# A change to a kernel

A Trainium2 kernel in Tile for eight cores. Each change is traced through the code before it is run; then its result is given, and at the end why.

## The inputs

From the reference program:

~~~python
kernel_name = 'mk_sandwich_d1_jaxref_r4_0ccf14'
_drawn_inputs = setup_float32
def setup_float32(seed: int=0):
    np.random.seed(seed)
    _w = jnp.asarray
    def _L0_attn_setup():
        import jax, jax.numpy as jnp
        import numpy as np
        HIDDEN = 256
        NUM_HEAD = 16
        HEAD_DIM = HIDDEN // NUM_HEAD
        B, S = (2, 512)
        key = jax.random.key(0)
        ks = jax.random.split(key, 9)
        std = 1.0 / np.sqrt(HIDDEN)
        x = jax.random.normal(ks[0], (B, S, HIDDEN), dtype=jnp.float32)
        Wq = jax.random.normal(ks[1], (HIDDEN, HIDDEN), dtype=jnp.float32) * std
        Wk = jax.random.normal(ks[2], (HIDDEN, HIDDEN), dtype=jnp.float32) * std
        Wv = jax.random.normal(ks[3], (HIDDEN, HIDDEN), dtype=jnp.float32) * std
        Wo = jax.random.normal(ks[4], (HIDDEN, HIDDEN), dtype=jnp.float32) * std
        bq = jax.random.normal(ks[5], (HIDDEN,), dtype=jnp.float32) * std
        bk = jax.random.normal(ks[6], (HIDDEN,), dtype=jnp.float32) * std
        bv = jax.random.normal(ks[7], (HIDDEN,), dtype=jnp.float32) * std
        bo = jax.random.normal(ks[8], (HIDDEN,), dtype=jnp.float32) * std
        return {'x': x, 'Wq': Wq, 'bq': bq, 'Wk': Wk, 'bk': bk, 'Wv': Wv, 'bv': bv, 'Wo': Wo, 'bo': bo}
    _L0_attn_in = _L0_attn_setup()
    def _L0_ffn_setup():
        import jax, jax.numpy as jnp
        import numpy as np
        HIDDEN = 256
        INTER = 1024
        key = jax.random.key(0)
        k1, k2, k3, k4, k5 = jax.random.split(key, 5)
        hidden_states = jax.random.normal(k1, (4, 512, HIDDEN), dtype=jnp.float32)
        W1 = jax.random.normal(k2, (HIDDEN, INTER), dtype=jnp.float32) * (1.0 / np.sqrt(HIDDEN))
        b1 = jax.random.normal(k3, (INTER,), dtype=jnp.float32) * 0.02
        W2 = jax.random.normal(k4, (INTER, HIDDEN), dtype=jnp.float32) * (1.0 / np.sqrt(INTER))
        b2 = jax.random.normal(k5, (HIDDEN,), dtype=jnp.float32) * 0.02
        return {'hidden_states': hidden_states, 'W1': W1, 'b1': b1, 'W2': W2, 'b2': b2}
    _L0_ffn_in = _L0_ffn_setup()
    _d = {'L0_attn_x': _L0_attn_in['x'], 'L0_attn_Wq': _L0_attn_in['Wq'], 'L0_attn_bq': _L0_attn_in['bq'], 'L0_attn_Wk': _L0_attn_in['Wk'], 'L0_attn_bk': _L0_attn_in['bk'], 'L0_attn_Wv': _L0_attn_in['Wv'], 'L0_attn_bv': _L0_attn_in['bv'], 'L0_attn_Wo': _L0_attn_in['Wo'], 'L0_attn_bo': _L0_attn_in['bo'], 'L0_ffn_W1': _L0_ffn_in['W1'], 'L0_ffn_b1': _L0_ffn_in['b1'], 'L0_ffn_W2': _L0_ffn_in['W2'], 'L0_ffn_b2': _L0_ffn_in['b2']}
    _x0 = _d['L0_attn_x']
    _d['L0_attn_x'] = jax.random.normal(jax.random.fold_in(jax.random.key(0), 1), (1, 4096, 256), dtype=_x0.dtype)
    del _x0
    return _d
def setup_float32(seed=0):
    import zlib
    import numpy as np
    out = dict(_drawn_inputs(seed))
    spreads = {}
    factors = {'L0_attn_bk': 8.0, 'L0_ffn_b1': 4.787, 'L0_ffn_b2': 3.454}
    for name, (base, spread) in spreads.items():
        noise = np.random.default_rng([zlib.crc32(name.encode()), seed]).standard_normal(out[name].shape)
        drawn = base * np.exp(spread * noise) if base else spread * noise
        out[name] = jnp.asarray(drawn.astype(out[name].dtype))
    for name, factor in factors.items():
        out[name] = (out[name] * factor).astype(out[name].dtype)
    return out
def setup_inputs():
    return {k: jnp.asarray(v).astype(jnp.bfloat16) for k, v in setup_float32(0).items()}
~~~

## The kernel

This version passes the check below. Lines that stand in the diff are not repeated here, as marked.

~~~python
import numpy as np
import concourse.bass as bass
import concourse.tile as tile
from concourse import mybir
BF = mybir.dt.bfloat16
# ... lines 6 to 13 stand in the diff
    return {}
def _consts():
    import ml_dtypes
    ident = np.eye(128, dtype=np.float32).astype(ml_dtypes.bfloat16)
    p = np.arange(128)
    par = np.stack([(p // 16) % 2 == 0, (p // 16) % 2 == 1], 1).astype(np.float32).astype(ml_dtypes.bfloat16)
    di = np.arange(16)
    mask = np.stack([(8 * di[None, :] + r >= p[:, None]) for r in range(8)], 0)
    mask = mask.transpose(1, 0, 2).astype(np.float32).astype(ml_dtypes.bfloat16)
    return ident, par, mask
DIAG = [
    [(0, 0), (1, 0)],
    [(0, 1), (1, 1), (0, 6)],
    [(0, 2), (1, 2), (0, 4)],
# ... lines 28 to 33 stand in the diff
    out = outs[0]
    ident_np, par_np, mask_np = _consts()
    ident_d = nc.inline_tensor(ident_np, name="c_ident")
    par_d = nc.inline_tensor(par_np, name="c_par")
    mask_d = nc.inline_tensor(mask_np, name="c_mask")
    from contextlib import ExitStack
# ... lines 40 to 292 stand in the diff
                        nc.tensor.matmul(pf[:, m, :], lhsT=w1[:, k, mm * 128:(mm + 1) * 128],
# ... lines 294 to 319 stand in the diff
~~~

## The check

Each version is built for the chip and then run in the instruction-level simulator with its race detector on. The run must end, and the outputs must be finite and agree with the reference within bounds. A version can fail by a data race, a semaphore race, a deadlock, NaN or inf, wrong values, a read of memory that it has not written, or a refusal by the build. The simulator fills memory that was never written with NaN and refuses most reads of bytes that still belong to an earlier tile. Tile gives a tile its slot at its first write; tiles of one tag take their slots in the order in which the code first writes them, while other ready work may be reordered; a deadlock over slots is found when the kernel is built.

## Change 1, to the kernel above

~~~diff
--- before.py
+++ after.py
@@ -6,8 +6,8 @@
 F32 = mybir.dt.float32
 ALU = mybir.AluOpType
 ACTF = mybir.ActivationFunctionType
-N_CORES = 8
 NCH = 4
+ORDER = [3, 0, 1, 2]
 EPS = 1e-5
 GROUPS = [list(range(8))]
 def input_shard_spec():
@@ -28,6 +28,23 @@
     [(0, 3), (1, 3), (0, 5), (1, 5)],
 ]
 DIAG_HALF = [(1, 4), (1, 6), (0, 7), (1, 7)]
+def make_sets(c):
+    banks = []
+    for t in range(8 * c):
+        for j in range(4):
+            banks.append((j, [(0, t, 0, 128), (1, t, 0, 128)], 512))
+    for row in DIAG + [DIAG_HALF]:
+        for j in range(4):
+            us = [(b, 8 * c + e, 16 * e, 128 - 16 * e) for b, e in row]
+            banks.append((j, us, sum(2 * u[3] for u in us)))
+    sets, cur = [], []
+    for bk_ in banks:
+        if len(cur) == 3 or (cur and cur[0][2] != bk_[2]):
+            sets.append(cur)
+            cur = []
+        cur.append(bk_)
+    sets.append(cur)
+    return sets
 def kernel(tc, ins, outs):
     nc = tc.nc
     x = ins["L0_attn_x"]
@@ -40,253 +57,387 @@
     with ExitStack() as st:
         cp = st.enter_context(tc.sbuf_pool(name="cp", bufs=1))
         wp = st.enter_context(tc.sbuf_pool(name="wp", bufs=2))
-        pp = st.enter_context(tc.sbuf_pool(name="pp", bufs=6))
+        pp = st.enter_context(tc.sbuf_pool(name="pp", bufs=8))
         ps = st.enter_context(tc.psum_pool(name="ps", bufs=1))
-        pid = nc.sync.partition_id()
+        st.enter_context(tc.manual_schedule())
         xf = x[0]
         xk_v = xf.rearrange("(g i p) d -> g p i d", i=4, p=128)
         xq_v = xf.rearrange("(c p r) d -> c p r d", p=128, r=8)
         xk = [cp.tile([128, 4, 256], BF, name=f"xk{g}") for g in range(8)]
         xq = cp.tile([128, NCH, 256], BF, name="xq")
-        nc.sync.dma_start(out=xk[0][:], in_=xk_v[0])
-        for c in range(NCH):
-            nc.sync.dma_start(out=xq[:, c, :].unsqueeze(1), in_=xq_v[c, :, bass.ds(pid, 1), :])
         ident = cp.tile([128, 128], BF, name="ident")
-        nc.scalar.dma_start(out=ident[:], in_=ident_d[:])
         wk = cp.tile([128, 2, 256], BF, name="wk")
         wq = cp.tile([128, 2, 256], BF, name="wq")
         wv = cp.tile([128, 2, 256], BF, name="wv")
-        nc.scalar.dma_start(out=wk[:], in_=ins["L0_attn_Wk"].rearrange("(k p) n -> p k n", p=128))
-        nc.scalar.dma_start(out=wq[:], in_=ins["L0_attn_Wq"].rearrange("(k p) n -> p k n", p=128))
-        nc.scalar.dma_start(out=wv[:], in_=ins["L0_attn_Wv"].rearrange("(k p) n -> p k n", p=128))
         bk = cp.tile([128, 2], BF, name="bk")
         bq = cp.tile([128, 2], BF, name="bq")
+        par = cp.tile([128, 2], BF, name="par")
+        bvB = cp.tile([128, 256], BF, name="bvB")
+        mask = cp.tile([128, 16], BF, name="mask")
+        pidA = nc.scalar.partition_id()
+        nc.sync.dma_start(out=xk[0][:], in_=xk_v[0])
+        c0 = ORDER[0]
+        nc.scalar.dma_start(out=xq[:, c0, :].unsqueeze(1), in_=xq_v[c0, :, bass.ds(pidA, 1), :])
+        nc.sync.dma_start(out=ident[:], in_=ident_d[:])
+        nc.sync.dma_start(out=wk[:], in_=ins["L0_attn_Wk"].rearrange("(k p) n -> p k n", p=128))
+        nc.scalar.dma_start(out=wq[:], in_=ins["L0_attn_Wq"].rearrange("(k p) n -> p k n", p=128))
         nc.sync.dma_start(out=bk[:], in_=ins["L0_attn_bk"].rearrange("(b p) -> p b", p=128))
         nc.sync.dma_start(out=bq[:], in_=ins["L0_attn_bq"].rearrange("(b p) -> p b", p=128))
-        par = cp.tile([128, 2], BF, name="par")
         nc.sync.dma_start(out=par[:], in_=par_d[:])
+        nc.sync.dma_start(out=wv[:], in_=ins["L0_attn_Wv"].rearrange("(k p) n -> p k n", p=128))
         nc.sync.dma_start(out=xk[1][:], in_=xk_v[1])
-        bvB = cp.tile([128, 256], BF, name="bvB")
-        nc.scalar.dma_start(out=bvB[:], in_=ins["L0_attn_bv"][:].partition_broadcast(128))
-        mask = cp.tile([128, 16], BF, name="mask")
-        nc.sync.dma_start(out=mask[:].unsqueeze(1), in_=mask_d[:, bass.ds(pid, 1), :])
+        nc.sync.dma_start(out=bvB[:], in_=ins["L0_attn_bv"][:].partition_broadcast(128))
         for g in range(2, 8):
             nc.sync.dma_start(out=xk[g][:], in_=xk_v[g])
+        pid = nc.sync.partition_id()
+        nc.sync.dma_start(out=mask[:].unsqueeze(1), in_=mask_d[:, bass.ds(pid, 1), :])
+        for c in ORDER[1:]:
+            nc.sync.dma_start(out=xq[:, c, :].unsqueeze(1), in_=xq_v[c, :, bass.ds(pid, 1), :])
+        epsT = cp.tile([128, 1], F32, name="epsT")
+        nc.gpsimd.memset(epsT[:], EPS)
         neghalf = cp.tile([128, 8], F32, name="neghalf")
         nc.gpsimd.memset(neghalf[:], -0.5)
         V = [cp.tile([128, 4, 16, 32], BF, name=f"V{g}") for g in range(8)]
         KT = [cp.tile([128, 2, 512], BF, name=f"KT{g}") for g in range(8)]
+        bqz = cp.tile([128, 2, 2], BF, name="bqz")
         for g in range(2):
             nc.gpsimd.memset(V[g][:, :, :, 16:32], 1.0)
+        nc.gpsimd.tensor_tensor(out=bqz[:], in0=bq[:].unsqueeze(2).to_broadcast([128, 2, 2]),
+                                in1=par[:].unsqueeze(1).to_broadcast([128, 2, 2]), op=ALU.mult)
+        parf = cp.tile([128, 2], F32, name="parf")
+        bqzf = cp.tile([128, 2, 2], F32, name="bqzf")
+        nc.gpsimd.tensor_copy(parf[:], par[:])
+        nc.gpsimd.tensor_copy(bqzf[:], bqz[:])
         wo = cp.tile([128, 4, 256], BF, name="wo")
-        nc.gpsimd.memset(wo[:], 0.0)
-        wo_v = ins["L0_attn_Wo"].rearrange("(b j q d) n -> j b d q n", b=2, j=4, q=2)
-        for j in range(4):
-            for b in range(2):
-                nc.sync.dma_start(out=wo[32 * j:32 * j + 16, 2 * b:2 * b + 2, :], in_=wo_v[j, b])
-        nc.sync.dma_start(out=wo[16:17, 0, :], in_=ins["L0_attn_bo"][:].unsqueeze(0))
         w1 = cp.tile([128, 2, 1024], BF, name="w1")
-        nc.sync.dma_start(out=w1[:], in_=ins["L0_ffn_W1"].rearrange("(k p) n -> p k n", p=128))
         w2 = cp.tile([128, 8, 256], BF, name="w2")
-        nc.sync.dma_start(out=w2[:], in_=ins["L0_ffn_W2"].rearrange("(k p) n -> p k n", p=128))
         ones0 = cp.tile([128, 128], BF, name="ones0")
-        nc.gpsimd.memset(ones0[:], 0.0)
-        nc.gpsimd.memset(ones0[0:1, :], 1.0)
         b1p = cp.tile([128, 1024], BF, name="b1p")
         b2p = cp.tile([128, 256], BF, name="b2p")
-        nc.gpsimd.memset(b1p[:], 0.0)
-        nc.gpsimd.memset(b2p[:], 0.0)
-        nc.sync.dma_start(out=b1p[0:1, :], in_=ins["L0_ffn_b1"][:].unsqueeze(0))
-        nc.sync.dma_start(out=b2p[0:1, :], in_=ins["L0_ffn_b2"][:].unsqueeze(0))
-        for g in range(2, 8):
-            nc.gpsimd.memset(V[g][:, :, :, 16:32], 1.0)
-        def ln_stats(srcs, n):
-            stt = wp.tile([128, n, 6], F32, tag=f"st{n}")
-            mv = wp.tile([128, n, 2], F32, tag=f"mv{n}")
-            rs = wp.tile([128, n], F32, tag=f"rs{n}")
-            for i in range(n):
-                nc.vector.bn_stats(stt[:, i, :], srcs[i])
-            for i in range(n):
-                nc.vector.bn_aggr(mv[:, i, :], stt[:, i, :])
-            nc.gpsimd.tensor_scalar(out=rs[:], in0=mv[:, :, 1], scalar1=EPS, scalar2=None, op0=ALU.add)
-            nc.gpsimd.tensor_tensor(out=rs[:], in0=rs[:], in1=neghalf[:, 0:n], op=ALU.pow)
-            return mv, rs
-        def bank(tag):
-            if tag == "s":
-                t = ps.tile([128, 3, 512], F32, tag="s", bufs=2, name="sbank")
-                return t[:, 0, :]
-            t = ps.tile([128, 512], F32, tag="m", bufs=1, name="mbank")
-            return t[:]
-        def norm_T(src, n, tag):
-            mv, rs = ln_stats([src[:, i, :] for i in range(n)], n)
-            xn = wp.tile([128, n, 256], BF, tag=f"xn{n}")
-            for i in range(n):
-                nc.vector.tensor_scalar(out=xn[:, i, :], in0=src[:, i, :], scalar1=mv[:, i, 0:1],
-                                        scalar2=rs[:, i:i + 1], op0=ALU.subtract, op1=ALU.mult)
-            pt = bank(tag).bitcast(BF)[:, 0:2 * n * 128].rearrange("p (k f) -> p k f", k=2)
+        def late_loads():
+            for g in range(2, 8):
+                nc.gpsimd.memset(V[g][:, :, :, 16:32], 1.0)
+            nc.gpsimd.memset(wo[:], 0.0)
+            nc.gpsimd.memset(ones0[:], 0.0)
+            nc.gpsimd.memset(ones0[0:1, :], 1.0)
+            nc.gpsimd.memset(b1p[:], 0.0)
+            nc.gpsimd.memset(b2p[:], 0.0)
+            wo_v = ins["L0_attn_Wo"].rearrange("(b j q d) n -> j b d q n", b=2, j=4, q=2)
+            for j in range(4):
+                for b in range(2):
+                    nc.sync.dma_start(out=wo[32 * j:32 * j + 16, 2 * b:2 * b + 2, :], in_=wo_v[j, b])
+            nc.sync.dma_start(out=wo[16:17, 0, :], in_=ins["L0_attn_bo"][:].unsqueeze(0))
+            nc.sync.dma_start(out=w1[:], in_=ins["L0_ffn_W1"].rearrange("(k p) n -> p k n", p=128))
+            nc.sync.dma_start(out=w2[:], in_=ins["L0_ffn_W2"].rearrange("(k p) n -> p k n", p=128))
+            nc.sync.dma_start(out=b1p[0:1, :], in_=ins["L0_ffn_b1"][:].unsqueeze(0))
+            nc.sync.dma_start(out=b2p[0:1, :], in_=ins["L0_ffn_b2"][:].unsqueeze(0))
+        def rstd(mv, n, eng, tag):
+            rs = wp.tile([128, n], F32, tag="rs" + tag, name="rs")
+            if eng == "act":
+                nc.scalar.activation(rs[:], mv[:, :, 1], ACTF.Ln, bias=epsT[:])
+                nc.scalar.activation(rs[:], rs[:], ACTF.Exp, scale=-0.5)
+            else:
+                nc.gpsimd.tensor_scalar(out=rs[:], in0=mv[:, :, 1], scalar1=EPS, scalar2=None, op0=ALU.add)
+                nc.gpsimd.tensor_tensor(out=rs[:], in0=rs[:], in1=neghalf[:, 0:n], op=ALU.pow)
+            return rs
+        def stats(src, mv, i):
+            stt = wp.tile([128, 6], F32, tag="stt", bufs=8, name="stt")
+            nc.vector.bn_stats(stt[:], src)
+            nc.vector.bn_aggr(mv[:, i, :], stt[:])
+        def norm(out_, src, mv, rs, i):
+            nc.vector.tensor_scalar(out=out_, in0=src, scalar1=mv[:, i, 0:1], scalar2=rs[:, i:i + 1],
+                                    op0=ALU.subtract, op1=ALU.mult)
+        def mbank():
+            return ps.tile([128, 512], F32, tag="m", bufs=1, name="mbank")
+        def transposes(dst, xn, n):
             for i in range(n):
                 for k in range(2):
-                    nc.tensor.transpose(pt[:, k, i * 128:(i + 1) * 128],
+                    nc.tensor.transpose(dst[:, k, i * 128:(i + 1) * 128],
                                         xn[:, i, k * 128:(k + 1) * 128], ident[:])
-            xT = wp.tile([128, 2, n * 128], BF, tag=f"xT{n}")
-            return pt, xT
-        def produce(g, tag, act=False):
-            pt, xT = norm_T(xk[g], 4, tag)
-            (nc.scalar.copy if act else nc.vector.tensor_copy)(xT[:], pt)
+        def vproj(pv, xT, i):
+            for k in range(2):
+                nc.tensor.matmul(pv, lhsT=xT[:, k, i * 128:(i + 1) * 128], rhs=wv[:, k, :],
+                                 start=(k == 0), stop=(k == 1))
+        def vevac(g, t0, n, pv):
+            nc.vector.tensor_tensor(
+                out=V[g][:, t0:t0 + n, :, 0:16],
+                in0=pv.rearrange("p i (h d) -> p i h d", d=16),
+                in1=bvB[:].rearrange("p (h d) -> p h d", d=16).unsqueeze(1).to_broadcast([128, n, 16, 16]),
+                op=ALU.add)
+        readyK, readyV = set(), set()
+        xns = {}
+        def prep_stats(g):
+            mv = wp.tile([128, 4, 2], F32, tag="mvk", name="mvk")
+            return mv
+        def produce_gen(g):
+            xn = xns.pop(g)
+            nxt = g + 1 < 8
+            pt = mbank()[:].bitcast(BF).rearrange("p (k f) -> p k f", k=2)
+            transposes(pt, xn, 4)
+            xT = wp.tile([128, 2, 512], BF, tag="xT", name="xT")
+            nc.vector.tensor_copy(xT[:], pt)
+            yield
+            if nxt:
+                mv = wp.tile([128, 4, 2], F32, tag="mvk", name="mvk")
+                xn2 = wp.tile([128, 4, 256], BF, tag="xn", name="xn")
             for b in range(2):
-                pk = bank(tag)
+                pk = mbank()
                 for k in range(2):
-                    nc.tensor.matmul(pk, lhsT=wk[:, k, b * 128:(b + 1) * 128], rhs=xT[:, k, :],
+                    nc.tensor.matmul(pk[:], lhsT=wk[:, k, b * 128:(b + 1) * 128], rhs=xT[:, k, :],
                                      start=(k == 0), stop=(k == 1))
-                if act:
-                    nc.scalar.activation(KT[g][:, b, :], pk, ACTF.Identity, bias=bk[:, b:b + 1])
-                else:
-                    nc.vector.tensor_scalar(out=KT[g][:, b, :], in0=pk, scalar1=bk[:, b:b + 1],
-                                            scalar2=None, op0=ALU.add)
+                nc.vector.tensor_scalar(out=KT[g][:, b, :], in0=pk[:], scalar1=bk[:, b:b + 1],
+                                        scalar2=None, op0=ALU.add)
+                if nxt:
+                    for i in (2 * b, 2 * b + 1):
+                        stats(xk[g + 1][:, i, :], mv, i)
+                    if b == 1:
+                        rs = rstd(mv, 4, "pool", "k")
+                if b == 1:
+                    readyK.update(range(4 * g, 4 * g + 4))
+                yield
             for h in range(2):
-                pv = bank(tag).rearrange("p (i n) -> p i n", i=2)
+                pv = mbank()[:].rearrange("p (i n) -> p i n", i=2)
                 for i in range(2):
-                    t = 2 * h + i
-                    for k in range(2):
-                        nc.tensor.matmul(pv[:, i, :], lhsT=xT[:, k, t * 128:(t + 1) * 128],
-                                         rhs=wv[:, k, :], start=(k == 0), stop=(k == 1))
-                nc.vector.tensor_tensor(
-                    out=V[g][:, 2 * h:2 * h + 2, :, 0:16],
-                    in0=pv.rearrange("p i (h d) -> p i h d", d=16),
-                    in1=bvB[:].rearrange("p (h d) -> p h d", d=16).unsqueeze(1).to_broadcast([128, 2, 16, 16]),
-                    op=ALU.add)
-        Qz = cp.tile([128, 2, 2, 512], BF, name="Qz")
-        pt, xT = norm_T(xq, 4, "s")
-        nc.scalar.copy(xT[:], pt)
+                    vproj(pv[:, i, :], xT, 2 * h + i)
+                vevac(g, 2 * h, 2, pv)
+                readyV.update((4 * g + 2 * h, 4 * g + 2 * h + 1))
+                if nxt:
+                    for i in (2 * h, 2 * h + 1):
+                        norm(xn2[:, i, :], xk[g + 1][:, i, :], mv, rs, i)
+                if h == 1 and nxt:
+                    xns[g + 1] = xn2
+                yield
+        Qz = {c: cp.tile([128, 2, 2, 128], BF, name=f"Qz{c}") for c in range(NCH)}
+        def qprep_gen():
+            cs = ORDER[1:]
+            mv = wp.tile([128, 3, 2], F32, tag="mvq", name="mvq")
+            xn = wp.tile([128, 3, 256], BF, tag="xnq", bufs=1, name="xnq")
+            for i, c in enumerate(cs):
+                stats(xq[:, c, :], mv, i)
+            rs = rstd(mv, 3, "pool", "q")
+            yield
+            for i, c in enumerate(cs):
+                norm(xn[:, i, :], xq[:, c, :], mv, rs, i)
+            yield
+            pt = mbank()[:].bitcast(BF)[:, 0:768].rearrange("p (k f) -> p k f", k=2)
+            transposes(pt, xn, 3)
+            xT = wp.tile([128, 2, 384], BF, tag="xTq", bufs=1, name="xTq")
+            nc.vector.tensor_copy(xT[:], pt)
+            yield
+            for b in range(2):
+                pq = mbank()
+                for k in range(2):
+                    nc.tensor.matmul(pq[:, 0:384], lhsT=wq[:, k, b * 128:(b + 1) * 128], rhs=xT[:, k, :],
+                                     start=(k == 0), stop=(k == 1))
+                for i, c in enumerate(cs):
+                    for q in range(2):
+                        nc.vector.tensor_scalar(out=Qz[c][:, b, q, :], in0=pq[:, i * 128:(i + 1) * 128],
+                                                scalar1=parf[:, q:q + 1], scalar2=bqzf[:, b, q:q + 1],
+                                                op0=ALU.mult, op1=ALU.add)
+                yield
+                yield
+            readyQ.update(cs)
+        readyQ = set()
+        mvA = wp.tile([128, 2, 2], F32, tag="mvA", bufs=1, name="mvA")
+        mvB = wp.tile([128, 3, 2], F32, tag="mvB", bufs=1, name="mvB")
+        xnA = wp.tile([128, 2, 256], BF, tag="xnA", bufs=1, name="xnA")
+        xnB = wp.tile([128, 3, 256], BF, tag="xnB", bufs=1, name="xnB")
+        stats(xk[0][:, 0, :], mvA, 0)
+        stats(xq[:, c0, :], mvA, 1)
+        rsA = rstd(mvA, 2, "act", "A")
+        for i in range(2):
+            stats(xk[0][:, 1 + i, :], mvB, i)
+        norm(xnA[:, 0, :], xk[0][:, 0, :], mvA, rsA, 0)
+        norm(xnA[:, 1, :], xq[:, c0, :], mvA, rsA, 1)
+        stats(xk[0][:, 3, :], mvB, 2)
+        rsB = rstd(mvB, 3, "act", "B")
+        SA = ps.tile([128, 3, 512], F32, tag="s", bufs=2, name="SA")
+        SB = ps.tile([128, 3, 512], F32, tag="s", bufs=2, name="SB")
+        ptA = SA[:, 0, :].bitcast(BF)[:, 0:512].rearrange("p (k f) -> p k f", k=2)
+        transposes(ptA, xnA, 2)
+        xTA = wp.tile([128, 2, 256], BF, tag="xTA", bufs=1, name="xTA")
+        nc.scalar.copy(xTA[:, 0, :], ptA[:, 0, :])
+        nc.vector.tensor_copy(xTA[:, 1, :], ptA[:, 1, :])
+        pkA = SA[:, 1, 0:256].rearrange("p (b f) -> p b f", b=2)
+        pqA = SA[:, 2, 0:256].rearrange("p (b f) -> p b f", b=2)
         for b in range(2):
-            pq = bank("s")
             for k in range(2):
-                nc.tensor.matmul(pq, lhsT=wq[:, k, b * 128:(b + 1) * 128], rhs=xT[:, k, :],
+                nc.tensor.matmul(pkA[:, b, :], lhsT=wk[:, k, b * 128:(b + 1) * 128], rhs=xTA[:, k, 0:128],
                                  start=(k == 0), stop=(k == 1))
+            for k in range(2):
+                nc.tensor.matmul(pqA[:, b, :], lhsT=wq[:, k, b * 128:(b + 1) * 128], rhs=xTA[:, k, 128:256],
+                                 start=(k == 0), stop=(k == 1))
+        for b in range(2):
+            nc.scalar.activation(KT[0][:, b, 0:128], pkA[:, b, :], ACTF.Identity, bias=bk[:, b:b + 1])
+        for b in range(2):
             for q in range(2):
-                nc.vector.tensor_scalar(out=Qz[:, b, q, :], in0=pq, scalar1=bq[:, b:b + 1],
-                                        scalar2=par[:, q:q + 1], op0=ALU.add, op1=ALU.mult)
-        produce(0, "s", act=True)
-        produce(1, "s", act=True)
-        Y = [cp.tile([128, 256], BF, name=f"Y{c}") for c in range(NCH)]
-        every = [cp.tile([128, 8, 256], BF, name=f"E{c}") for c in range(NCH)]
-        def attention(c):
-            OT = ps.tile([128, 4, 128], F32, tag="o", bufs=1, name="OT")
-            banks = []
-            for t in range(8 * c):
-                for j in range(4):
-                    banks.append((j, [(0, t, 0, 128), (1, t, 0, 128)], 512))
-            for row in DIAG + [DIAG_HALF]:
-                for j in range(4):
-                    us = [(b, 8 * c + e, 16 * e, 128 - 16 * e) for b, e in row]
-                    banks.append((j, us, sum(2 * u[3] for u in us)))
-            sets, cur = [], []
-            for bk_ in banks:
-                if len(cur) == 3 or (cur and cur[0][2] != bk_[2]):
-                    sets.append(cur)
-                    cur = []
-                cur.append(bk_)
-            sets.append(cur)
-            started = set()
-            def scores(s):
-                S = ps.tile([128, 3, 512], F32, tag="s", bufs=2, name="S")
-                offs = [0] * len(s)
-                nu = max(len(us) for _, us, _ in s)
-                for k in range(nu):
+                nc.vector.tensor_scalar(out=Qz[c0][:, b, q, :], in0=pqA[:, b, :], scalar1=parf[:, q:q + 1],
+                                        scalar2=bqzf[:, b, q:q + 1], op0=ALU.mult, op1=ALU.add)
+        readyK.add(0)
+        readyQ.add(c0)
+        for i in range(3):
+            norm(xnB[:, i, :], xk[0][:, 1 + i, :], mvB, rsB, i)
+        def prologue_B():
+            ptB = SB[:, 0, :].bitcast(BF)[:, 0:768].rearrange("p (k f) -> p k f", k=2)
+            transposes(ptB, xnB, 3)
+            xTB = wp.tile([128, 2, 384], BF, tag="xTB", bufs=1, name="xTB")
+            nc.scalar.copy(xTB[:, 0, :], ptB[:, 0, :])
+            nc.vector.tensor_copy(xTB[:, 1, :], ptB[:, 1, :])
+            for b in range(2):
+                for k in range(2):
+                    nc.tensor.matmul(SB[:, 1 + b, 0:384], lhsT=wk[:, k, b * 128:(b + 1) * 128],
+                                     rhs=xTB[:, k, :], start=(k == 0), stop=(k == 1))
+            nc.scalar.activation(KT[0][:, 0, 128:512], SB[:, 1, 0:384], ACTF.Identity, bias=bk[:, 0:1])
+            nc.vector.tensor_scalar(out=KT[0][:, 1, 128:512], in0=SB[:, 2, 0:384], scalar1=bk[:, 1:2],
+                                    scalar2=None, op0=ALU.add)
+            readyK.update((1, 2, 3))
+            return xTB
+        def boot_gen(xTB):
+            pv = mbank()[:].rearrange("p (i n) -> p i n", i=2)
+            vproj(pv[:, 0, :], xTA, 0)
+            vproj(pv[:, 1, :], xTB, 0)
+            vevac(0, 0, 2, pv)
+            readyV.update((0, 1))
+            mv = wp.tile([128, 4, 2], F32, tag="mvk", name="mvk")
+            xn2 = wp.tile([128, 4, 256], BF, tag="xn", name="xn")
+            for i in range(4):
+                stats(xk[1][:, i, :], mv, i)
+            rs = rstd(mv, 4, "pool", "k")
+            yield
+            pv = mbank()[:].rearrange("p (i n) -> p i n", i=2)
+            for i in range(2):
+                vproj(pv[:, i, :], xTB, 1 + i)
+            vevac(0, 2, 2, pv)
+            readyV.update((2, 3))
+            for i in range(4):
+                norm(xn2[:, i, :], xk[1][:, i, :], mv, rs, i)
+            xns[1] = xn2
+            yield
+        def background():
+            for g in range(1, 8):
+                yield from produce_gen(g)
+                if g == 1:
+                    late_loads()
+            yield from qprep_gen()
+        def scores(c, s):
+            S = ps.tile([128, 3, 512], F32, tag="s", bufs=2, name="S")
+            offs = [0] * len(s)
+            nu = max(len(us) for _, us, _ in s)
+            assert c in readyQ
+            for k in range(nu):
+                for i, (j, us, _) in enumerate(s):
+                    if k >= len(us):
+                        continue
+                    b, t, q0, w = us[k]
+                    assert t in readyK, t
+                    g, ti = divmod(t, 4)
+                    r = slice(32 * j, 32 * j + 32)
+                    nc.tensor.matmul(
+                        S[:, i, offs[i]:offs[i] + 2 * w],
+                        lhsT=KT[g][r, b, ti * 128:(ti + 1) * 128],
+                        rhs=Qz[c][r, b, :, q0:q0 + w],
+                        start=True, stop=True, tile_position=(32 * j, 0))
+                    offs[i] += 2 * w
+            return S
+        def exps(c, s, S):
+            w = s[0][2]
+            P = pp.tile([128, 3, 512], BF, tag="P", name="P")
+            nc.scalar.activation(P[:, 0:len(s), 0:w], S[:, 0:len(s), 0:w], ACTF.Exp, scale=0.25)
+            i = 0
+            while i < len(s):
+                us = s[i][1]
+                n = 1
+                while i + n < len(s) and s[i + n][1] == us:
+                    n += 1
+                off = 0
+                runs = []
+                for b, t, q0, w_ in us:
+                    if t < 8 * c:
+                        off += 2 * w_
+                        continue
+                    if runs and runs[-1][2] == w_:
+                        runs[-1][1] += 2
+                    else:
+                        runs.append([off, 2, w_])
+                    off += 2 * w_
+                for o, cnt, w_ in runs:
+                    ap = P[:, i:i + n, o:o + cnt * w_].rearrange("p n (m w) -> p n m w", w=w_)[:, :, :, 0:16]
+                    nc.gpsimd.tensor_tensor(
+                        out=ap, in0=ap,
+                        in1=mask[:].unsqueeze(1).unsqueeze(1).to_broadcast([128, n, cnt, 16]),
+                        op=ALU.mult)
+                i += n
+            return P
+        OTs, started = {}, set()
+        def pv_mm(c, s, P, last):
+            if c not in OTs:
+                OTs[c] = ps.tile([128, 4, 128], F32, tag="o", bufs=1, name="OT")
+            OT = OTs[c]
+            offs = [0] * len(s)
+            nu = max(len(us) for _, us, _ in s)
+            for k in range(nu):
+                for q in range(2):
                     for i, (j, us, _) in enumerate(s):
                         if k >= len(us):
                             continue
                         b, t, q0, w = us[k]
+                        assert t in readyV, t
                         g, ti = divmod(t, 4)
-                        r = slice(32 * j, 32 * j + 32)
+                        head = 8 * b + 2 * j + q
                         nc.tensor.matmul(
-                            S[:, i, offs[i]:offs[i] + 2 * w],
-                            lhsT=KT[g][r, b, ti * 128:(ti + 1) * 128],
-                            rhs=Qz[r, b, :, c * 128 + q0:c * 128 + q0 + w],
-                            start=True, stop=True, tile_position=(32 * j, 0))
-                        offs[i] += 2 * w
-                return S
-            def exps(s, S):
-                w = s[0][2]
-                P = pp.tile([128, 3, 512], BF, tag="P", name="P")
-                nc.scalar.activation(P[:, 0:len(s), 0:w], S[:, 0:len(s), 0:w], ACTF.Exp, scale=0.25)
-                i = 0
-                while i < len(s):
-                    us = s[i][1]
-                    n = 1
-                    while i + n < len(s) and s[i + n][1] == us:
-                        n += 1
-                    off = 0
-                    runs = []
-                    for b, t, q0, w_ in us:
-                        if t < 8 * c:
-                            off += 2 * w_
-                            continue
-                        if runs and runs[-1][2] == w_:
-                            runs[-1][1] += 2
-                        else:
-                            runs.append([off, 2, w_])
-                        off += 2 * w_
-                    for o, cnt, w_ in runs:
-                        ap = P[:, i:i + n, o:o + cnt * w_].rearrange("p n (m w) -> p n m w", w=w_)[:, :, :, 0:16]
-                        nc.gpsimd.tensor_tensor(
-                            out=ap, in0=ap,
-                            in1=mask[:].unsqueeze(1).unsqueeze(1).to_broadcast([128, n, cnt, 16]),
-                            op=ALU.mult)
-                    i += n
-                return P
-            def pv(s, P, last):
-                offs = [0] * len(s)
-                nu = max(len(us) for _, us, _ in s)
-                for k in range(nu):
-                    for q in range(2):
-                        for i, (j, us, _) in enumerate(s):
-                            if k >= len(us):
-                                continue
-                            b, t, q0, w = us[k]
-                            g, ti = divmod(t, 4)
-                            head = 8 * b + 2 * j + q
-                            nc.tensor.matmul(
-                                OT[32 * j:32 * j + 32, 2 * b + q, q0:q0 + w],
-                                lhsT=V[g][:, ti, head, :],
-                                rhs=P[:, i, offs[i] + q * w:offs[i] + (q + 1) * w],
-                                start=(j not in started), stop=(last),
-                                tile_position=(0, 32 * j), skip_group_check=True)
-                            started.add(j)
-                    for i, (j, us, _) in enumerate(s):
-                        if k < len(us):
-                            offs[i] += 2 * us[k][3]
-            prev = None
-            for n, s in enumerate(sets):
-                S = scores(s)
-                if prev is not None:
-                    pv(*prev, False)
-                P = exps(s, S)
-                prev = (s, P)
-            pv(*prev, True)
-            return OT
-        def epilogue(c, OT, tail):
-            tg = "s" if tail else "m"
-            sh = wp.tile([128, 512], F32, tag="sh")
+                            OT[32 * j:32 * j + 32, 2 * b + q, q0:q0 + w],
+                            lhsT=V[g][:, ti, head, :],
+                            rhs=P[:, i, offs[i] + q * w:offs[i] + (q + 1) * w],
+                            start=((c, j) not in started), stop=(last),
+                            tile_position=(0, 32 * j), skip_group_check=True)
+                        started.add((c, j))
+                for i, (j, us, _) in enumerate(s):
+                    if k < len(us):
+                        offs[i] += 2 * us[k][3]
+        Y = [cp.tile([128, 256], BF, name=f"Y{c}") for c in range(NCH)]
+        every = [cp.tile([128, 8, 256], BF, name=f"E{c}") for c in range(NCH)]
+        def front(c, OT):
+            sh = wp.tile([128, 512], F32, tag="sh", name="sh")
             OTf = OT[:].rearrange("p g q -> p (g q)")
+            On = wp.tile([128, 4, 128], BF, tag="On", name="On")
             nc.vector.stream_shuffle(out=sh[:], in_=OTf, mask=[16 + (i % 16) for i in range(32)])
             nc.vector.reciprocal(sh[:], sh[:])
-            On = wp.tile([128, 4, 128], BF, tag="On")
             nc.vector.tensor_tensor(out=On[:].rearrange("p g q -> p (g q)"), in0=OTf, in1=sh[:], op=ALU.mult)
-            pa = bank(tg)[:, 0:256]
+            return On
+        def epilogue_gen(c, On, tail):
+            eng = "act" if tail else "pool"
+            def bank():
+                if tail:
+                    return ps.tile([128, 3, 512], F32, tag="s", bufs=2, name="sbank")[:, 0, :]
+                return mbank()[:]
+            yield
+            yield
+            pa = bank()[:, 0:256]
             for g in range(4):
                 nc.tensor.matmul(pa, lhsT=On[:, g, :], rhs=wo[:, g, :], start=(g == 0), stop=(g == 3))
-            mv, rs = ln_stats([pa], 1)
-            t1 = wp.tile([128, 256], F32, tag="t1")
-            nc.vector.tensor_scalar(out=t1[:], in0=pa, scalar1=mv[:, 0, 0:1], scalar2=rs[:, 0:1],
-                                    op0=ALU.subtract, op1=ALU.mult)
-            x1 = wp.tile([128, 1, 256], F32, tag="x1")
-            nc.vector.tensor_tensor(out=x1[:, 0, :], in0=t1[:], in1=xq[:, c, :], op=ALU.add)
-            pt, hT = norm_T(x1, 1, tg)
+            mv = wp.tile([128, 1, 2], F32, tag="mve", name="mve")
+            stats(pa, mv, 0)
+            rs = rstd(mv, 1, eng, "e")
+            t1 = wp.tile([128, 256], F32, tag="t1", name="t1")
+            norm(t1[:], pa, mv, rs, 0)
+            x1 = wp.tile([128, 256], F32, tag="x1", name="x1")
+            nc.vector.tensor_tensor(out=x1[:], in0=t1[:], in1=xq[:, c, :], op=ALU.add)
+            mv = wp.tile([128, 1, 2], F32, tag="mve", name="mve")
+            stats(x1[:], mv, 0)
+            rs = rstd(mv, 1, eng, "e")
+            hn = wp.tile([128, 1, 256], BF, tag="hn", name="hn")
+            norm(hn[:, 0, :], x1[:], mv, rs, 0)
+            for _ in range(4):
+                yield
+            pt = bank().bitcast(BF)[:, 0:256].rearrange("p (k f) -> p k f", k=2)
+            transposes(pt, hn, 1)
+            hT = wp.tile([128, 2, 128], BF, tag="hT", name="hT")
             nc.vector.tensor_copy(hT[:], pt)
-            a1 = wp.tile([128, 8, 128], BF, tag="a1")
+            yield
+            yield
+            a1 = wp.tile([128, 8, 128], BF, tag="a1", name="a1")
             for h in range(2):
-                pf = bank(tg).rearrange("p (m q) -> p m q", q=128)
+                pf = bank().rearrange("p (m q) -> p m q", q=128)
                 for m in range(4):
                     mm = 4 * h + m
                     for k in range(2):
@@ -294,26 +445,69 @@
                                          rhs=hT[:, k, :], start=(k == 0), stop=False)
                     nc.tensor.matmul(pf[:, m, :], lhsT=b1p[:, mm * 128:(mm + 1) * 128], rhs=ones0[:],
                                      start=False, stop=True)
-                nc.vector.tensor_scalar(out=a1[:, 4 * h:4 * h + 4, :], in0=pf, scalar1=0.0, scalar2=None,
-                                        op0=ALU.max)
-            pg = bank(tg)[:, 0:256]
+                    if m == 1:
+                        yield
+                if tail and h == 1:
+                    nc.scalar.activation(a1[:, 4 * h:4 * h + 4, :], pf, ACTF.Relu)
+                else:
+                    nc.vector.tensor_scalar(out=a1[:, 4 * h:4 * h + 4, :], in0=pf, scalar1=0.0, scalar2=None,
+                                            op0=ALU.max)
+                yield
+            pg = bank()[:, 0:256]
             for m in range(8):
                 nc.tensor.matmul(pg, lhsT=a1[:, m, :], rhs=w2[:, m, :], start=(m == 0), stop=False)
+                if m == 3:
+                    yield
             nc.tensor.matmul(pg, lhsT=ones0[:], rhs=b2p[:], start=False, stop=True)
-            mv, rs = ln_stats([pg], 1)
-            t2 = wp.tile([128, 256], F32, tag="t1")
-            nc.vector.tensor_scalar(out=t2[:], in0=pg, scalar1=mv[:, 0, 0:1], scalar2=rs[:, 0:1],
-                                    op0=ALU.subtract, op1=ALU.mult)
-            nc.vector.tensor_tensor(out=Y[c][:], in0=t2[:], in1=x1[:, 0, :], op=ALU.add)
+            mv = wp.tile([128, 1, 2], F32, tag="mve", name="mve")
+            stats(pg, mv, 0)
+            rs = rstd(mv, 1, eng, "e")
+            t2 = wp.tile([128, 256], F32, tag="t1", name="t2")
+            norm(t2[:], pg, mv, rs, 0)
+            nc.vector.tensor_tensor(out=Y[c][:], in0=t2[:], in1=x1[:], op=ALU.add)
             with tc.collective(replica_groups=GROUPS, shared_outs=[every[c][:]], sems=1) as cc:
                 (recv,) = cc.sems
                 cc.remote_dma_broadcast_einops(every[c][:], Y[c][:], remote_sem=recv, repeat="R p f -> S p R f")
                 cc.wait_inc(recv, 16, acquire=[every[c][:]])
             nc.sync.dma_start(
                 out=out[0].rearrange("(c p r) d -> c p r d", p=128, r=8)[c], in_=every[c][:])
-        for c in range(NCH):
-            if c + 1 < NCH:
-                produce(2 * c + 2, "m")
-                produce(2 * c + 3, "m")
-            OT = attention(c)
-            epilogue(c, OT, c == NCH - 1)
+            yield
+        allsets = [(c, s, i == n - 1) for c in ORDER for (n, L) in [(len(make_sets(c)), make_sets(c))]
+                   for i, s in enumerate(L)]
+        N = len(allsets)
+        S = {0: scores(allsets[0][0], allsets[0][1])}
+        xTB = prologue_B()
+        bgs = [boot_gen(xTB), background()]
+        Ps = {}
+        pend = []
+        hold = -1
+        def bg_step():
+            while bgs:
+                try:
+                    next(bgs[0])
+                    return
+                except StopIteration:
+                    bgs.pop(0)
+        for n in range(N):
+            c, s, last = allsets[n]
+            if n + 1 < N:
+                c1, s1, _ = allsets[n + 1]
+                while c1 not in readyQ or any(u[1] not in readyK for b_ in s1 for u in b_[1]):
+                    print("forced", n)
+                    bg_step()
+                S[n + 1] = scores(*allsets[n + 1][:2])
+            P = exps(c, s, S.pop(n))
+            pend.append((n, c, s, P, last))
+            bg_step()
+            if n % 2 == 0 or n == N - 1:
+                while pend and (n == N - 1 or (pend[0][0] < n and n >= hold)):
+                    m, c_, s_, P_, last_ = pend.pop(0)
+                    while any(u[1] not in readyV for b_ in s_ for u in b_[1]):
+                        print("forcedV", n)
+                        bg_step()
+                    pv_mm(c_, s_, P_, last_)
+                    if last_:
+                        bgs.append(epilogue_gen(c_, front(c_, OTs[c_]), n == N - 1))
+                        hold = n + 3
+        while bgs:
+            bg_step()
~~~

### Trace

1. Hunks in diff order.
 - Header: `N_CORES` goes, `ORDER = [3, 0, 1, 2]` arrives.
 - `make_sets(c)` moves to module level.
 - Setup: pool `pp` goes to 8 slots, `tc.manual_schedule()` is entered, and the loads are reordered, some issued from the scalar queue with `pidA`. New tiles are `epsT`, `parf`, `bqz`, `bqzf`; `late_loads` defers memsets and weights.
 - Production becomes the generators `produce_gen`, `qprep_gen` and `boot_gen`. The prologue uses PSUM tiles `SA` and `SB` of tag "s". `Qz` splits into one tile per chunk.
 - Attention splits into `scores`, `exps`, `pv_mm`, driven by one list `allsets`.
 - The epilogue becomes `front` plus `epilogue_gen`; the tail takes "s" banks and ACT for rstd.

2. Header. `GROUPS` is built from `range(8)`, and no printed line reads `N_CORES`. The lines left out before this change are replaced in the diff, so no printed use dangles.

3. PSUM space. "s" is 2 slots of 3 banks, "m" one, "o" one: 8 banks. The Trainium skill's PSUM page gives 8 banks of 2 KiB, so it fits exactly, as before. In SBUF `pp` grows by two more P slots of 3 KiB; V (32 KiB), xk, KT and `every` (16 KiB each) and P (24 KiB) leave the sum far from the limit.

4. Who writes the new operands? `bqz` is `bq*par`, both loaded by sync DMAs issued earlier; `parf` and `bqzf` are copies on Pool. Q becomes `pq*par + bq*par`, equal to the old `(pq+bq)*par`. Both scalars are F32, so the shared-dtype rule for two scalar operands holds. `epsT` is set by memset before `Ln(var + eps)`, and `Exp(-0.5*Ln)` gives the reciprocal root. All operands on Pool are in SBUF.

5. Prologue indices. `xnA` holds key tile 0 and query chunk 3. `mvB` slots 0, 1, 2 hold tiles 1, 2, 3: the loop writes 0 and 1, then `stats(xk[0][:, 3, :], mvB, 2)`. `KT[0]` gets columns 0:128 from `pkA` and 128:512 from `SB` banks 1 and 2. In `boot_gen` tile 1 is `xTB` index 0, and tiles 2 and 3 are `1 + i`. All match.

6. Accumulation in shared banks. In `pkA` the order is b=0 k=0, k=1, then b=1 k=0, k=1. The second start clears the bits of the bank, but group b=0 has finished, so its data stay. `pqA` is in its own bank. The `pf` groups run one m after another, and the yield after m=1 falls between groups.

7. Do ACT and DVE collide on bank 0 in `nc.scalar.copy(xTA[:, 0, :], ptA[:, 0, :])` and `nc.vector.tensor_copy(xTA[:, 1, :], ptA[:, 1, :])`? Both read one bank, which the PSUM page counts as a collision if simultaneous. Dependencies within one PSUM tile are tracked by bank across engines, so these two are serialised. `manual_schedule` by its name concerns order; its definition is not printed, and nothing shows that it removes waits. The other paired reads use different banks.

8. Score banks. In a set, bank i holds a single j, so no two row tiles write one bank within an S tile. A slot is reused only after `exps` has read it, which separates the row tiles of successive S tiles.

9. Tag "s" slots, in order of first writes: SA, S0, SB, S1. SA takes one, S0 the other. SB is first written in `prologue_B`, after every read of SA in the text, so it takes SA's slot. S1 is written before `exps(0)`: does it find a slot? S0 is still held, but all reads of SB are already issued in `prologue_B`, so SB's slot comes free. From then on, iteration n writes S[n+1] after `exps(n-1)`, with only S[n] held. At most two are live. An allocator rotating strictly in the order of first writes would hand S1 the slot of S0, but S1 takes a slot that is free, with SB's the one that can be released.

10. Set counts. Chunk 3 has 96+16 full banks in 38 sets, plus 2 half sets: 40. Chunk 0 has 6+2=8, chunk 1 has 16+2=18, chunk 2 has 27+2=29. N=95, and the last index 94 is even.

11. P slots. At an even n the list holds n-2, n-1, n, and two are popped. After a `last_`, `hold = n + 3`. For n=40, sets 38 and 39 are popped, hold is 43, and the next pop is at n=44 with 40 to 44 waiting: 5 tiles. The other borders (48, 66) repeat this. 8 slots suffice.

12. Are K, V and Q there on time? Set 5 needs key tile 4 at n=4. Four background steps are done, and K of group 1 needs step 5, so the forcing loop runs one. Set 33 needs tile 30 (group 7): step 35 is forced at n=32 as needed. At n=39 chunk 0 needs `readyQ`, and the loop drains `qprep_gen`, whose `readyQ.update(cs)` runs on the resume after its last yield. The empty list then ends `bg_step`, and the condition is already met, so there is no endless loop. `readyV` is forced likewise.

13. Ones columns. `late_loads` runs after `produce_gen(1)` ends and before group 2 sets any `readyV`, so `V[2..7][..., 16:32]` are written before their reads. `wo`, `w1`, `b1p` and the rest precede the first epilogue, which comes after `background()`.

14. Tags "m" and "On". Only `bgs[0]` runs, so two generators never interleave on the single "m" bank, and each bank's reads are issued before the next request. An epilogue has 14 yields: chunk 3 runs n=41 to 54, chunk 0 from 55 to 68, chunk 1 from 69 to 82. `front` occurs at n=40, 48, 66, 94. The third On at 66 needs chunk 3's On, read at step 43. No slot waits on a later read. The tail begins after `exps(94)`, so both "s" slots come free.

15. OT. `started` is now keyed by (c, j), so each chunk's first matmul in a quadrant clears that quadrant. Its full-width units for b=0, 1 and q=0, 1 cover all columns. `front` reads OT before the next chunk's first `pv_mm`, and the single "o" slot is released by then.

16. Exchange. All cores emit the chunks in the same order 3, 0, 1, 2, each with its own `every[c]`, `Y[c]` and wait of 16. Each core sends before its `wait_inc` of 16, so that wait forms no cycle. The out rows are still indexed by c.

17. Weighing. No step leaves a fault. The riskiest new access is the write of S1 while S0 is unread; it closes with `readyK.update((1, 2, 3))` at the end of `prologue_B`, by which every read of SB has been issued. The remaining doubt is how `manual_schedule` treats slots and waits, which the printed lines do not define. The forecast is a pass.

Verdict before the run: it passes the check (chance of passing: 83 in 100).

### Result

The version passed the check.

## Why change 1 passed

A near version deadlocked:

~~~text
concourse.bass_interp.DeadlockException: Deadlock detected!
Tile OT_2754 (needed by I-2755, InstMatmult from kernel.py::387) is waiting for a slot of tag 'o' of pool 'ps' (bufs=1); all of that tag's slots are held by OT_2515.
If the tiles on a line above must be live at the same time, raise bufs= for their tag or give some of them another tag.
Core 0, ins I-2756, InstMatmult from kernel.py::387 deadlocked waiting for instruction I-2755, InstMatmult from kernel.py::387 to start in instruction I-2756
Core 0, ins I-2757, InstMatmult from kernel.py::387 deadlocked waiting for instruction I-2756, InstMatmult from kernel.py::387 to start in instruction I-2757
[cut]
~~~

From that version to this one:

~~~diff
--- before.py
+++ after.py
@@ -8,5 +8,5 @@
 ACTF = mybir.ActivationFunctionType
 NCH = 4
-ORDER = [3, 2, 0, 1]
+ORDER = [3, 0, 1, 2]
 EPS = 1e-5
 GROUPS = [list(range(8))]
@@ -397,10 +397,5 @@
         Y = [cp.tile([128, 256], BF, name=f"Y{c}") for c in range(NCH)]
         every = [cp.tile([128, 8, 256], BF, name=f"E{c}") for c in range(NCH)]
-        def epilogue_gen(c, OT, tail):
-            eng = "act" if tail else "pool"
-            def bank():
-                if tail:
-                    return ps.tile([128, 3, 512], F32, tag="s", bufs=2, name="sbank")[:, 0, :]
-                return mbank()[:]
+        def front(c, OT):
             sh = wp.tile([128, 512], F32, tag="sh", name="sh")
             OTf = OT[:].rearrange("p g q -> p (g q)")
@@ -409,4 +404,11 @@
             nc.vector.reciprocal(sh[:], sh[:])
             nc.vector.tensor_tensor(out=On[:].rearrange("p g q -> p (g q)"), in0=OTf, in1=sh[:], op=ALU.mult)
+            return On
+        def epilogue_gen(c, On, tail):
+            eng = "act" if tail else "pool"
+            def bank():
+                if tail:
+                    return ps.tile([128, 3, 512], F32, tag="s", bufs=2, name="sbank")[:, 0, :]
+                return mbank()[:]
             yield
             yield
@@ -506,5 +508,5 @@
                     pv_mm(c_, s_, P_, last_)
                     if last_:
-                        bgs.append(epilogue_gen(c_, OTs[c_], n == N - 1))
+                        bgs.append(epilogue_gen(c_, front(c_, OTs[c_]), n == N - 1))
                         hold = n + 3
         while bgs:
~~~

The access that could most easily break is the first `pv_mm` of a new chunk. Tag "o" has `bufs=1`, so `OTs[c] = ps.tile([128, 4, 128], F32, tag="o", bufs=1, name="OT")` gets its slot only once every reader of the previous OT has finished. The line `bgs.append(epilogue_gen(c_, front(c_, OTs[c_]), n == N - 1))` calls `front` at once, so its reads precede the next chunk's matmuls in the code.

In the near version those reads sat inside `epilogue_gen`, a Python generator that runs nothing until `bg_step` reaches it. Counted from the code with its `ORDER = [3, 2, 0, 1]`, chunk 2's epilogue fills n=71 to 84. Chunk 1's first `pv_mm` comes at n=82, before chunk 0's OT has been read. The message shows `OT_2754` waiting for the slot held by `OT_2515`; these are likely the OTs of chunks 1 and 0, though it does not name chunks.

The new `ORDER` alone would not help: chunk 0's lazy reads would come at n=55, after chunk 1's write at n=52 (not run). The message states the slot rule; the lateness follows from the code.

On a chip. No chip run of this version is shown, and a pass in the simulator leaves that open.

The trace in hindsight. The forecast was right. Step 15 decided it: "`front` reads OT before the next chunk's first `pv_mm`". Step 14 counted the background queue correctly but did not use it to show why the immediate call matters, and step 17 named S1 as the riskiest access instead.

Step 7 is false in "The other paired reads use different banks": `prologue_B` reads `ptB` in bank 0 of `SB` with both `nc.scalar.copy` and `nc.vector.tensor_copy`. Bank tracking serialises that pair too. The set counts 40, 8, 18, 29 and the 14 yields recount correctly.

Step 17's doubt about `manual_schedule` is settled for this kernel's slots by the build, and for this run's waits in the simulator only; step 7's reading of it was a guess from its name.

To carry over. When an epilogue becomes a queued generator, check that the reads freeing a single-slot PSUM tile are issued before the next tile of that tag is first written. Count the queue's steps against the shortest chunk.
